# A change to a kernel

A Trainium2 kernel in raw Bass. Each change is traced through the code before it is run; then its result is given, and at the end why.

## The inputs

The reference program's inputs, by name, type and shape:

~~~text
x: float32 [8, 100, 256]
ctx_512: float32 [8, 361, 128]
L0_attn_Wk: float32 [256, 256]
L0_attn_bk: float32 [256]
L0_attn_Wv: float32 [256, 1024]
L0_attn_bv: float32 [1024]
L0_attn_Wf: float32 [1024, 256]
L0_attn_bf: float32 [256]
L0_xattn_Wq: float32 [256, 256]
L0_xattn_bq: float32 [256]
L0_xattn_Wk: float32 [128, 256]
L0_xattn_bk: float32 [256]
L0_xattn_Wv: float32 [128, 256]
L0_xattn_bv: float32 [256]
L0_ffn_W_shared: float32 [256, 256]
L0_ffn_b_shared: float32 [256]
L0_ffn_W_experts: float32 [8, 256, 256]
L0_ffn_b_experts: float32 [8, 256]
L0_ffn_W_router: float32 [8, 256]
L0_ffn_b_router: float32 [8]
L1_attn_w_qkv: float32 [768, 256]
L1_attn_w_proj: float32 [256, 256]
L1_attn_b_proj: float32 [256]
L1_xattn_Wq: float32 [256, 256]
L1_xattn_bq: float32 [256]
L1_xattn_Wk: float32 [128, 256]
L1_xattn_bk: float32 [256]
L1_xattn_Wv: float32 [128, 256]
L1_xattn_bv: float32 [256]
L1_xattn_Wo: float32 [256, 256]
L1_xattn_bo: float32 [256]
L1_ffn_centroids: float32 [8, 256]
L1_ffn_routing_bias: float32 [8]
L1_ffn_Wfc_r: float32 [8, 1024, 256]
L1_ffn_Wproj_r: float32 [8, 256, 1024]
L1_ffn_Wfc_sh: float32 [2, 1024, 256]
L1_ffn_Wproj_sh: float32 [2, 256, 1024]
L2_attn_w_qkv: float32 [256, 768]
L2_attn_b_qkv: float32 [768]
L2_attn_w_proj: float32 [256, 256]
L2_attn_b_proj: float32 [256]
L2_xattn_Wq: float32 [256, 1024]
L2_xattn_Wk: float32 [128, 1024]
L2_xattn_Wv: float32 [128, 1024]
L2_xattn_Wo: float32 [1024, 256]
L2_xattn_bo: float32 [256]
L2_ffn_w1_w: float32 [1024, 256]
L2_ffn_w1_s: float32 [1024]
L2_ffn_w2_w: float32 [1024, 256]
L2_ffn_w2_s: float32 [1024]
L2_ffn_h1_w: float32 [1024, 1024]
L2_ffn_h1_s: float32 [1024]
L2_ffn_h2_w: float32 [1024, 1024]
L2_ffn_h2_s: float32 [1024]
L2_ffn_w3_w: float32 [256, 1024]
L2_ffn_w3_s: float32 [256]
L3_attn_Wq: float32 [256, 256]
L3_attn_Wk: float32 [256, 64]
L3_attn_Wv: float32 [256, 64]
L3_attn_Wo: float32 [256, 256]
L3_xattn_Wq: float32 [256, 256]
L3_xattn_Wkv: float32 [512, 128]
L3_xattn_Wo: float32 [256, 256]
L3_ffn_gru_w_ih: float32 [3072, 256]
L3_ffn_gru_w_hh: float32 [3072, 1024]
L3_ffn_expr_w: float32 [1024, 256]
L3_ffn_ctx_w: float32 [1024, 256]
L3_ffn_ctx_b: float32 [1024]
L3_ffn_gate_w: float32 [8, 512, 256]
L3_ffn_up_w: float32 [8, 512, 256]
L3_ffn_down_w: float32 [8, 256, 512]
L3_ffn_shared_gate_w: float32 [512, 256]
L3_ffn_shared_up_w: float32 [512, 256]
L3_ffn_shared_down_w: float32 [256, 512]
~~~

## The kernel

This version passes the check below. Parts that the changes do not touch are left out, as marked.

~~~python
from contextlib import ExitStack, contextmanager
import numpy as np
import concourse.bass as bass
from concourse import mybir
F32 = mybir.dt.float32
I32 = mybir.dt.int32
BF16 = mybir.dt.bfloat16
ACT = mybir.ActivationFunctionType
ALU = mybir.AluOpType
AX = mybir.AxisListType.X
B, S, D, E = 8, 100, 256, 8
T = B * S
P = 128
C = D // P
NK, KR, KC = 361, 121, 3
# ... lines 16 to 66 left out
AT_PIECES = 0
# ... lines 68 to 76 left out
KINDS = dict(A=("first", "whole", "mixture", "turned", "cross"), B=("causal", "wide"), C=("band", "cross"))
ROUNDS = dict(causal=1, wide=8, first=1, whole=1, mixture=0, turned=1, cross=4, band=1)
TILES_OF = dict(causal=2, wide=8, first=2, whole=1, mixture=0, turned=1, cross=8, band=2)
MASKED_TILES = dict(causal=2, wide=0, first=2, whole=0, mixture=0, turned=0, cross=0, band=2)
SCALED = dict(causal=0, wide=8, first=0, whole=0, mixture=0, turned=1, cross=0, band=0)
PEAKS = dict(causal=0, wide=8, first=0, whole=1, mixture=0, turned=1, cross=0, band=0)
# ... lines 83 to 90 left out
        self.before, self.now = dict(d_evac=2, a_evac=2), {}
        self.lap, self.per, self.parity = None, {}, {"d": 0, "a": 0}
    def add(self, key, n=1):
# ... lines 94 to 120 left out
def build(nc, dram, out):
    with ExitStack() as ctx:
# ... lines 123 to 142 left out
        banks = ctx.enter_context(nc.psum_tensor("banks", [P, 8, 512], F32))
        turned = scratch("turned", (B, D * S))
# ... lines 145 to 197 left out
        earlier = arena[0:S, at_sort:at_sort + S]
# ... lines 199 to 212 left out
        whh = arena[:, AT_PIECES:AT_PIECES + 36864].bitcast(BF16).rearrange("p (u j c s n) -> p u j c s n", u=8, j=4, c=2, s=3)
# ... lines 214 to 224 left out
        hs_tops = state.bitcast(BF16).rearrange("p (i u r t) -> p i u r t", i=2, u=8, t=2)[:, :, :, :, 1]
# ... lines 226 to 233 left out
        gates_T = gru(2 * 384).rearrange("p (c m r) -> p c m r", c=2, m=12)
        pair_sum = gru(2 * 96).rearrange("p (c m b) -> p c m b", c=2, m=12)
        rest_sum = gru(2 * 64).rearrange("p (c m b) -> p c m b", c=2, m=8)
        pre = gru(2 * 64).rearrange("p (c m b) -> p c m b", c=2, m=8)
# ... lines 238 to 289 left out
        sorted_x = sorted_flat.rearrange("p (i w) -> p i w", i=ROW_RING)
        sorted_ids = sorted_flat.bitcast(I32).rearrange("p (i w) -> p i w", i=ROW_RING)[:, :, D:D + 1]
        assert 19200 + ROW_RING * (D + 1) <= 21400
        h3 = arena[:, 10240:13440].rearrange("p (f t) -> p f t", f=4)
        silu3 = arena[:, 13440:14240].rearrange("p (r t) -> p r t", r=2)
        at = 0
        def room(n, start=None):
            nonlocal at
            if start is not None:
                at = start
            a = arena[:, at:at + n]
            at += n
            return a
        def common(start):
            a = {}
            a["qA"] = room(4 * T, start).rearrange("p (c t) -> p c t", c=4)
            a["pT"] = room(H * KC * S)
            a["oT"] = room(8 * S)
            a["tops"] = room(4 * P)[0:S].rearrange("p (c n) -> p c n", c=4)
            a["sT"] = room(416)
            a["rec"] = room(13)
            a["R"] = room(416)
            return a
        mem = dict(A=common(WA_USED))
        here = mem["A"]
        here["ctx"] = room(B * NKP).rearrange("p (b k) -> p b k", b=B)
        here["vX"] = room(2 * KC * 512).rearrange("p (u c n) -> p u c n", u=2, c=KC)
        shared_at = at
        here["kS"] = room(4 * T).rearrange("p (c t) -> p c t", c=4)
        here["vA"] = room(2 * 1024).rearrange("p (u n) -> p u n", u=2)
        shared_end = at
        here["kX"] = room(3 * 4 * NK, shared_at).rearrange("p (u c k) -> p u c k", u=3, c=4)
        assert at <= shared_end
        ybv = room(D, shared_end)
        yq = room(4)
        yk = room(4)
        k1 = room(2 * C * NK).rearrange("p (u c k) -> p u c k", u=2, c=C)
        v1 = room(2 * KC * D).rearrange("p (u c n) -> p u c n", u=2, c=KC)
        P1 = here["pT"][0:S, 4000:4000 + 2 * NKP].rearrange("p (u k) -> p u k", u=2)
        gates4 = room(2 * P)[0:S].rearrange("p (g b e) -> p g b e", g=2, b=4)
        gT = room(2 * S).rearrange("p (g s) -> p g s", g=2)
        f_b4 = room(D)
        bf_row = room(D)[0:1]
        bo_row = room(D)[0:1]
        xbv = room(D)
        rtb = room(E)
        abv = room(8)
        ak = room(4)
        assert at <= ARENA, at
        mem["B"] = here = {}
        here["ctx"] = room(B * NKP, WB_USED).rearrange("p (b k) -> p b k", b=B)
        vbv = room(D)
        xbo_row = room(D)[0:1]
        cbq = room(4)
        cbk = room(4)
        here["tops"] = room(4 * P)[0:S].rearrange("p (c n) -> p c n", c=4)
        here["vC"] = room(2 * 512).rearrange("p (u n) -> p u n", u=2)
        here["sT"] = room(416)
        here["rec"] = room(13)
        here["R"] = room(416)
        here["oT"] = room(4 * S)
        oTw = room(8 * S)
        here["pT"] = room(H * S)
        pTw = room(2 * 2 * KC * S).rearrange("p (u i n) -> p u i n", u=2, i=2)
        Pw = room(4 * 2 * NKP)[0:S].rearrange("p (u i k) -> p u i k", u=4, i=2)
        kW = room(4 * NK).rearrange("p (u k) -> p u k", u=4)
        vW = room(2 * KC * 1024).rearrange("p (u c n) -> p u c n", u=2, c=KC)
        qk = room(2 * 8 * 4 * S).rearrange("p (g c t) -> p g c t", g=2, c=8)
        assert at <= AT_WORK2, at
        mem["C"] = common(WB_N + WC_N)
        here = mem["C"]
        here["kS"] = room(T)
        turn = room(2 * 8 * S).rearrange("p (u n) -> p u n", u=2)
        vS = room(B * P).rearrange("p (b n) -> p b n", b=B)
        wo_by_kv = room(4 * D, 36000).rearrange("p (c n) -> p c n", c=4)
        assert at <= ARENA, at
        here["kX"] = room(3 * 4 * NK, 0).rearrange("p (u c k) -> p u c k", u=3, c=4)
        here["vX"] = room(2 * KC * 512).rearrange("p (u c n) -> p u c n", u=2, c=KC)
        here["ctx"] = room(B * NKP).rearrange("p (b k) -> p b k", b=B)
        assert 7168 <= at - B * NKP and at <= AT_WC, at
# ... lines 370 to 376 stand in the diff
            "picked", "placed", "tiles_known", "zero_set", "xt_full", "xt_evac", "y_ready",
            "l_zero", "l_sorted", "l_held", "l_up0", "l_up1", "l_up2", "l_down0", "l_down1", "l_down2", "l_shared",
            "l_px0", "l_px1", "l_px2", "l_py0", "l_py1", "l_back0", "l_back1", "l_back2", "l_back3",
            "l_const", "l_scales", "l_x", "l_xb", "l_wv", "l_wf", "l_wa", "l_wb", "l_wc", "l_rb", "l_w2", "l_s0", "l_s1",
            "l_s2", "l_s3", "l_w3", "l_gru0", "l_gru1", "l_cw", "l_h0", "l_h1", "l_gu", "l_dn", "l_ew", "l_seen", "l_expr", "e_out0", "e_out1", "multiplied", "summed", "squared", "split", "l_split0", "l_split1", "l_split2", "split_out0", "split_out1",
            "o_turn", "l_out")
        sem = {name: ctx.enter_context(nc.semaphore(name)) for name in names}
        block = ctx.enter_context(nc.Block())
        RING = {"d": 4, "a": 6}
        MARK = {}
        UNIT = {}
        def load_of(stage, t):
            return 16 * (stage * sum(k % 3 == t % 3 for k in range(PAIR_TILES + 1)) + t // 3 + 1)
        def rows_of(stage, t, ring):
            return 16 * (stage * sum(k % ring == t % ring for k in range(PAIR_TILES)) + t // ring + 1)
        def kind_of(ph, i):
            return KINDS[ph][i // B] if 0 <= i < B * len(KINDS[ph]) else None
        def before(table, ph, i, own=0):
            n = own
            for p, kinds in KINDS.items():
                if p == ph:
                    return n + sum(table[kinds[m // B]] for m in range(i))
                n += B * sum(table[k] for k in kinds)
        def norms_before(ph, s, g):
            return 2 * sum(len(kinds) + 1 for p, kinds in KINDS.items() if p < ph) + 2 * s + g
        def next_at(ph):
            return items_of(ph) - 3, 1
        def items_of(ph):
            return B * len(KINDS[ph])
        def columns_of(b, n=1):
            return slice(b * S, (b + n) * S)
        def is_soon(ph, s):
            return s > 0 and out_lag(KINDS[ph][s - 1]) == 2
        def group_slot(ph, s, g):
            return B * s + 4 * g - 3 + (1 if is_soon(ph, s) else 0)
        def out_lag(kind):
            return 0 if kind == "mixture" else 2 if kind in ("turned", "first") else 1
        def unit_of(key):
            e, k = UNIT[key]
            return banks[:, 6 + e, :], "m_full%d" % e, "m_evac%d" % e, k
        def stored(i):
            return 16 * (i // 2 + 1)
        def drain_units(i, r):
            return {(15, r): range(3 * r, 3 * r + 3), (16, 0): range(12, 15), (16, 1): range(15, 18), (16, 2): range(18, 21), (16, 3): range(21, 24)
                    }.get((i, r), ())
        def gate_of(m):
            return 1 - m // 12, m % 12 // 4, m % 4
        def staged_at(m):
            c, g, k = gate_of(m)
            return staged[c][:, 4 * g + k]
        early_h = block_of(WB_USED, 8, HALF)
        def early_units(i, r):
            return {(38, 1): (0,), (38, 3): (1,), (39, 0): (2,), (39, 1): (3,), (39, 2): (4,), (39, 3): (5,), (40, 0): (6, 7)}.get((i, r), ())
        def key_chunk(c):
            return slice(120 * c, 120 * c + KR)
        EXACT = ((0, 121), (121, 241), (241, 361))
        def strip(j):
            return slice(32 * j, 32 * j + 32)
        def wa(name, *k):
            return cut(WA, AT_WA, name, *k)
        def wb(name, *k):
            return cut(WB, AT_WB, name, *k)
        def wc(name, *k):
            return cut(WC, AT_WC, name, *k)
        def like(dst, src):
            return src if len(dst.shape) == 2 else src.rearrange("p (a b) -> p a b", a=dst.shape[1])
        @block.tensor
        def _(pe):
            n = Count(pe, sem)
            def open_unit(ring):
                n.wait(ring + "_evac", n.got(ring + "_evac") - 1)
                bank = RING[ring] + n.parity[ring]
                n.parity[ring] ^= 1
                return banks[:, bank, :], n.add(ring + "_evac")
            def evacuated(ring, unit=None):
                n.wait(ring + "_evac", n.got(ring + "_evac") if unit is None else unit)
            def full(ring, last):
                last.then_inc(sem[ring + "_full"], 1)
                n.add(ring + "_full")
            def turn_rows(ring, src, chunks):
# ... lines 457 to 510 left out
            def group_work(ph, i, r):
                part = slice(r * P, (r + 1) * P)
                for s, kind in enumerate(KINDS[ph]):
                    for g in range(2):
# ... lines 515 to 518 left out
                        if kind == "band":
# ... lines 520 to 530 left out
                            if at_ == 1:
                                project_group(ph, ("q", r, 0), wc("wq", C)[:, :, part], s, g)
                                project_group(ph, ("q", r, 1), wc("wqs", C)[:, :, part], s, g)
                        if kind in ("first", "causal"):
# ... lines 535 to 538 left out
                            if at_ == 1:
                                project_group(ph, ("q", r), wq[:, :, part], s, g)
                        if kind == "wide" and at_ >= 0 and (at_, r) >= (0, 2) and (at_, r) < (2, 0):
                            lo, hi = ((0, 2), (2, 4), (4, 5), (5, 6), (6, 7), (7, 8))[4 * at_ + r - 2]
                            for c in range(lo, hi):
# ... lines 544 to 546 left out
                        if kind == "turned" and at_ == 1:
                            project_group(ph, ("q", r) if r < 2 else ("k", r - 2), wa("s_wqkv", C)[:, :, part], s, g)
# ... lines 549 to 670 left out
            def key_rows(ph, i, t):
# ... lines 672 to 676 left out
                if kind == "whole":
                    wait("sc_free", before(ROUNDS, ph, i + 1))
                    for c, (lo, hi) in enumerate(EXACT):
                        last = nc.tensor.transpose(banks[0:hi - lo, 4, columns_of(c)], P1[:, i % 2, lo:hi], ident[0:S, 0:S])
                elif kind == "turned":
# ... lines 682 to 726 left out
            def weighted_values(ph, i):
# ... lines 728 to 730 left out
                if kind == "turned":
# ... lines 732 to 735 left out
                elif kind == "whole":
                    need(ph, "vX", i, 1)
                    u, full_ = open_m(ph, "pv", i)
                    for c, (lo, hi) in enumerate(EXACT):
                        last = nc.tensor.matmul(u[0:S, 0:D], pT[0:hi - lo, columns_of(c)], v1[0:hi - lo, i % 2, c, :],
# ... lines 741 to 765 left out
            def out_product(ph, i):
# ... lines 767 to 776 left out
                elif kind == "turned":
# ... lines 778 to 814 left out
            def wide_step(ph, i, r, e):
# ... lines 816 to 832 left out
                if 0 <= p < 8 * B:
# ... lines 834 to 838 left out
                    for jj in range(2):
                        for c, (lo, hi) in enumerate(EXACT):
                            last = nc.tensor.transpose(banks[0:hi - lo, 4 + jj, columns_of(c)], Pw[:, p % 4, jj, lo:hi], ident[0:S, 0:S])
# ... lines 842 to 848 left out
                if 0 <= p - 1 < 8 * B:
# ... lines 850 to 856 left out
                    for c, (lo, hi) in enumerate(EXACT):
                        for jj in range(2):
                            head = 2 * u + jj
                            last = nc.tensor.matmul(wide_out[0][64 * jj:64 * jj + 64, columns_of(u % 4)],
                                                    vW[0:hi - lo, j % 2, c, 64 * head:64 * head + 64],
                                                    pTw[0:hi - lo, (p - 1) % 2, jj, columns_of(c)], start=c == 0, stop=c == KC - 1,
# ... lines 863 to 867 left out
            def stream(ph):
                for i in range(-3, items_of(ph) + 2):
# ... lines 870 to 881 left out
                    for r in range(4):
# ... lines 883 to 898 left out
                        if now in ("whole", "turned") and r == 1:
# ... lines 900 to 921 left out
                        if kind_of(ph, i - 2) == "turned" and r == 1:
# ... lines 923 to 929 left out
                        if kind_of(ph, i - 2) == "turned" and r == 2:
# ... lines 931 to 934 left out
                        if then in ("turned", "causal") and r == 2:
# ... lines 936 to 1036 left out
            evacuated("a")
            for b in range(1, B):
                shared_row(b)
            MARK["shared1_down"] = n.value("d_full", n.got("d_evac"))
            turn_pairs(0, 0)
            ups = []
            RING["a"] = 2
            for t in range(PAIR_TILES + 1):
                if t + 1 < PAIR_TILES:
                    turn_pairs(0, t + 1)
                if t < PAIR_TILES:
                    ups.append(pairs_up(t))
                if t >= 1:
                    pairs_down(t - 1, ups[t - 1])
            RING["a"] = 6
            pe.wait_ge(sem["l_up%d" % shared_slot], load_of(0, PAIR_TILES))
            features(up_w[shared_slot], range(16))
            evacuated("a")
            pe.wait_ge(sem["l_down%d" % shared_slot], load_of(0, PAIR_TILES))
            down(h0T, down_w[shared_slot], 8)
            pe.wait_ge(sem["l_wb"], 16 * 4)
            pe.wait_ge(sem["l_ctxs"], 32)
            stream("B")
            pe.wait_ge(sem["l_w2"], 32)
            for q, (f, half) in enumerate(TWO_HALVES):
                if q == 2:
                    turn_rest("B")
                all_features("a", [(w1[:, kk, f * P:(f + 1) * P], XNT[:, kk, :]) for kk in range(C)], half)
                all_features("d", [(w2[:, kk, f * P:(f + 1) * P], XNT[:, kk, :]) for kk in range(C)], half)
            evacuated("d")
            MARK["slots"] = []
            for i in range(16):
                source = h0T if i < 8 else h1T
                if i == 8:
                    evacuated("a")
                pe.wait_ge(sem["l_s%d" % (i % 4)], 16 * (i // 4 + 1))
                for half in range(2):
                    k = all_features("a", [(slots[i % 4][:, kk, :], source[:, kk, :]) for kk in range(8)], half)
                MARK["slots"].append(n.value("a_evac", k))
            evacuated("a")
            pe.wait_ge(sem["l_w3"], 32)
            down(h0T, w3, 8)
            pe.wait_ge(sem["l_wc"], 16)
            pe.wait_ge(sem["l_ctxs"], 48)
            pe.wait_ge(sem["l_wo"], 16 * 24)
            stream("C")
            turn_rest("C")
            def input_gates(units):
                for v, m in enumerate(units):
                    c, g, k = gate_of(m)
                    ring = "ad"[v % 2]
                    u, _ = open_unit(ring)
                    for kk in range(C):
                        last = nc.tensor.matmul(u[:, 0:4 * S], wih[c][:, kk, g, k, :], XNT[:, kk, columns_of(4, 4)],
                                                start=kk == 0, stop=kk == C - 1)
                    full(ring, last)
            def expressions(i):
                rows = min(P, T - i * P)
                for q, ring in enumerate("ad"):
                    u, _ = open_unit(ring)
                    for kk in range(C):
                        last = nc.tensor.matmul(u[0:rows, :], XNT[:, kk, i * P:i * P + rows], ew[:, kk, 512 * q:512 * q + 512],
                                                start=kk == 0, stop=kk == C - 1)
                    full(ring, last)
            MARK["xw"] = {key: n.value(key, n.got(key)) for key in ("d_evac", "a_evac")}
            input_gates(range(12))
            pe.wait_ge(sem["l_cw"], 32)
            pe.wait_ge(sem["zeroed"], 1)
            u, k = open_unit("d")
            for j in range(4):
                for kk in range(C):
                    nc.tensor.matmul(u[32 * j:32 * j + 32, 0:256], mean[:, kk, :], cw[:, kk, 256 * j:256 * j + 256],
                                     start=kk == 0, stop=False, skip_group_check=True)
                last = nc.tensor.matmul(u[32 * j:32 * j + 32, 0:256], ones8, cb[0:1, 256 * j:256 * j + 256],
                                        start=False, stop=True, skip_group_check=True)
            full("d", last)
            MARK["h0"] = n.value("d_evac", n.got("d_evac"))
            pe.wait_ge(sem["l_ew"], 16)
            for i in range(TILES):
                expressions(i)
# ... lines 1117 to 1127 stand in the diff
                pe.wait_ge(sem["picked"], lap + 1)
                chosen_l = work_l[:, 11, 0, :]
                nc.tensor.matmul(banks[0:ROWS, bank, 0:E], earlier_l, chosen_l, start=True, stop=True, skip_group_check=True)
                nc.tensor.matmul(banks[0:ROWS, bank, E:2 * E], ones[0:ROWS, 0:ROWS], chosen_l, start=True, stop=True, skip_group_check=True
# ... lines 1132 to 1142 stand in the diff
                for i in range(2):
                    step_of(i, 4 * t + 2 * i)
            for lap in range(1, LAPS):
                with pe.Fori(0, LAP // 2 - 1) as t:
                    for i in range(2):
                        step_of(i, 4 * t + (2 * LAP * lap + 2 * i))
                for i in range(2):
                    step_of(i, 2 * LAP * lap + 2 * (LAP - 2) + 2 * i)
                    if i == 0:
                        rank_lap(lap, 4)
            def penalty_sum():
                pe.wait_ge(sem["pen_in"], 1)
                nc.tensor.matmul(banks[0:S, 3, 0:1], ones[0:ROWS, 0:S], pen[0:ROWS, 8:9], start=True, stop=True).then_inc(sem["pen_full"], 1)
            def gated_up(t):
                pairs_ready(1, t)
                for u_, ring in enumerate("ad"):
                    u, k = open_unit(ring)
                    for f in range(4):
                        for kk in range(C):
                            last = nc.tensor.matmul(u[:, f * P:f * P + P], gate_up_w[t % 3][:, u_, kk, f * P:f * P + P], pair_xT[:, t % 2, kk, :],
                                                    start=kk == 0, stop=kk == C - 1, skip_group_check=True)
                    full(ring, last)
                MARK["up1"].append(n.value("d_full", k))
                return k
            def gated_down(t, k):
                evacuated("d", k)
                pe.wait_ge(sem["l_down%d" % (t % 3)], load_of(1, t))
                u, k = open_unit("d")
                for f in range(4):
                    last = nc.tensor.matmul(u[:, 0:D], pair_h[:, t % 2, f, :], small_down_w[t % 3][:, f, :], start=f == 0, stop=f == 3)
                full("d", last)
                MARK["down1"].append(n.value("d_full", k))
            def gated_features(i):
                for u_ in range(2):
                    f = i // 2
                    all_features("a", [(shared_gu[:, u_, kk, f * P:(f + 1) * P], XNT[:, kk, :]) for kk in range(C)], i % 2)
            pe.wait_ge(sem["l_gu"], 16)
            for i in range(7):
                gated_features(i)
            rank_lap(LAPS, 2)
            gated_features(7)
            def held_rows(batches):
                for b in batches:
                    tokens("d", [(h3[:, f, columns_of(b)], held_down[:, f, :]) for f in range(4)], D)
            pe.wait_ge(sem["l_held"], 16)
            pe.wait_ge(sem["prod_done"], 7)
            held_rows(range(4))
            pe.wait_ge(sem["prod_done"], 8)
            held_rows(range(4, 5))
            evacuated("a")
            turn_pairs(1, 0)
            ups = []
            for t in range(PAIR_TILES + 1):
                if t + 1 < PAIR_TILES:
                    turn_pairs(1, t + 1)
                if t < PAIR_TILES:
                    ups.append(gated_up(t))
                if t == 11:
                    penalty_sum()
                if t >= 1:
                    gated_down(t - 1, ups[t - 1])
            held_rows(range(5, B))
        @block.scalar
        def _(act):
            n = Count(act, sem)
            def take():
                n.next("a_full")
                bank = RING["a"] + n.parity["a"]
                n.parity["a"] ^= 1
                n.add("a_evac")
                return banks[:, bank, :]
            def evac(dst, rows, cols, func=ACT.Copy, scale=1.0):
                nc.scalar.activation(dst, like(dst, take()[0:rows, 0:cols]), func, scale=scale).then_inc(sem["a_evac"], 1)
            def taken(*key):
                u, full_, evac_, value = unit_of(key)
                act.wait_ge(sem[full_], value)
                return u, evac_
            def evacuate(dst, rows, cols, *key, func=ACT.Copy, bias=0.0, scale=1.0):
                u, evac_ = taken(*key)
                nc.scalar.activation(dst, u[0:rows, 0:cols], func, bias=bias, scale=scale).then_inc(sem[evac_], 1)
            def group_work(ph, i, r):
                qA = mem[ph].get("qA")
                for s, kind in enumerate(KINDS[ph]):
                    for g in range(2):
# ... lines 1227 to 1242 left out
                        if kind == "wide" and at_ >= 0 and (at_, r) >= (0, 2) and (at_, r) < (2, 0):
                            lo, hi = ((0, 2), (2, 4), (4, 5), (5, 6), (6, 7), (7, 8))[4 * at_ + r - 2]
                            for c in range(lo, hi):
# ... lines 1246 to 1254 left out
                        if kind == "turned" and at_ == 1:
# ... lines 1256 to 1286 left out
            def values_of(ph, i, half):
                lo, hi, rows = ((0, 2, 120), (2, 3, KR))[half]
                u, evac_ = taken(ph, "vX", i, half)
                dst = mem[ph]["vX"][0:rows, i % 2, lo:hi, :].rearrange("p c (h e) -> p c h e", h=H)[:, :, :, 0:HD]
                nc.scalar.activation(dst, u[0:rows, 0:(hi - lo) * D].rearrange("p (c h e) -> p c h e", h=H, e=HD), ACT.Copy
# ... lines 1292 to 1340 left out
            def stream(ph):
                nc.scalar.preload_act_table(ACT.Exp)
                for i in range(-3, items_of(ph) + 2):
# ... lines 1344 to 1351 left out
                    for r in range(4):
                        if now in ("first", "band", "causal") and r < 2:
                            exponentials(ph, i, r)
                        if then in ("whole", "turned") and r == 0:
                            row_exponentials(ph, i + 1)
                        if now in ("whole", "turned") and r == 1:
# ... lines 1358 to 1378 left out
                        if past == "turned" and r == 0:
# ... lines 1380 to 1383 left out
                        if kind_of(ph, i - 2) == "turned" and r == 1:
# ... lines 1385 to 1398 left out
                        if then in ("first", "turned") and r == 2:
# ... lines 1400 to 1452 left out
            act.wait_ge(sem["xw0"], 16)
# ... lines 1454 to 1459 left out
            act.wait_ge(sem["xw1"], 16)
# ... lines 1461 to 1463 left out
            def half_of(i, c, at_):
                k = 2 * i + c + 1
                act.wait_ge(sem["pre"], at_(4, k))
                nc.scalar.activation(rz[:, c], pre[:, c], ACT.Sigmoid).then_inc(sem["rz_done"], 1)
                nc.scalar.activation(omz[:, c], pre[:, c, 4:8], ACT.Sigmoid, scale=-1.0)
                act.wait_ge(sem["n_in"], at_(4, k))
                nc.scalar.activation(cand[:, c], t1[:, c], ACT.Tanh).then_inc(sem["n_done"], 1)
# ... lines 1471 to 1526 left out
        def _(dve):
            n = Count(dve, sem)
            steps = [0]
            def step(ins):
                steps[0] += 1
                ins.then_inc(sem["v_step"], 1)
                dve.wait_ge(sem["v_step"], steps[0])
# ... lines 1534 to 1541 left out
                dve.sem_clear(sem["v_step"])
# ... lines 1543 to 1546 left out
                    dve.sem_clear(sem["v_step"])
                    steps[0] = 0
            def take():
                n.next("d_full")
                bank = RING["d"] + n.parity["d"]
                n.parity["d"] ^= 1
                n.add("d_evac")
                return banks[:, bank, :]
# ... lines 1555 to 1627 left out
            def rotated(dst, key, scale, shift):
                rotations[0] += 1
                turn_c, turn_s = turn[:, rotations[0] % 2, 0:4 * S], turn[:, rotations[0] % 2, 4 * S:]
                for part, (name, t) in enumerate((("cos", turn_c), ("sin", turn_s))):
                    u, _ = taken(*key, part)
                    table = cst(name).unsqueeze(1).to_broadcast([P, 4, S])
                    emptied_now(nc.vector.scalar_tensor_tensor(kernel_rows(t, 4), kernel_rows(u, 4), scale, table, ALU.mult, ALU.mult),
                                *key, part)
# ... lines 1636 to 1697 left out
            def divided(ph, i):
# ... lines 1699 to 1705 left out
                elif kind != "turned":
# ... lines 1707 to 1780 left out
            def stream(ph):
                for i in range(-3, items_of(ph) + 2):
# ... lines 1783 to 1788 left out
                    for r in range(4):
# ... lines 1790 to 1809 left out
                        if then == "turned" and r == 1:
# ... lines 1811 to 1831 left out
                        if kind_of(ph, i - 2) == "turned" and r == 2:
# ... lines 1833 to 1923 left out
            def pair_tiles(stage, between=lambda t: None):
                def turned(t):
                    dve.wait_ge(sem["xt_full"], stage * PAIR_TILES + t + 1)
                    nc.vector.tensor_copy(pair_xT[:, t % 2].rearrange("p k t -> p (k t)"), banks[:, t % 2, 0:D]).then_inc(sem["xt_evac"], 1)
                turned(0)
                for t in range(PAIR_TILES + 1):
                    if t + 1 < PAIR_TILES:
                        turned(t + 1)
# ... lines 1932 to 1984 left out
                if q == 2:
                    n.add("a_evac", 4)
                n.next("a_evac")
                emptied(nc.vector.scalar_tensor_tensor(h0T[:, f, half * HALF:(half + 1) * HALF], take()[:, 0:HALF],
                                                       s2[:, 1, f:f + 1], silu2[:, q % 2, :], ALU.mult, ALU.mult))
            n.add("a_evac", 32)
            def split_weights(v):
                x, y = split_in[v % 3], split_out[v % 2].rearrange("p (c s g n) -> p s c g n", c=2, s=3, g=3)
                tops = x.bitcast(BF16).rearrange("p (g c n t) -> p c g n t", g=3, c=2, t=2)[:, :, :, :, 1]
                whole = x.rearrange("p (g c n) -> p c g n", g=3, c=2)
                dve.wait_ge(sem["l_split%d" % (v % 3)], 64 * (v // 3 + 1))
                if v >= 2:
                    dve.wait_ge(sem["split_out%d" % (v % 2)], 16 * (v // 2))
                for c in range(2):
                    nc.vector.tensor_copy(y[:, 0, c], tops[:, c])
                for c in range(2):
                    last = nc.vector.tensor_tensor(whole[:, c], whole[:, c], tops[:, c], ALU.subtract)
                step(last)
                for c in range(2):
                    nc.vector.tensor_copy(y[:, 1, c], tops[:, c])
                for c in range(2):
                    last = nc.vector.tensor_tensor(y[:, 2, c], whole[:, c], tops[:, c], ALU.subtract)
                last.then_inc(sem["split"], 1)
            for v in range(32):
                split_weights(v)
            dve.wait_ge(sem["l_w3"], 32)
            for b in range(B):
                xs = X[:, b * D:(b + 1) * D]
                emptied(nc.vector.tensor_tensor(y2[0:S, b % 2, :], take()[0:S, 0:D], w3s[0:S, :], ALU.mult))
                own()
                step(nc.vector.tensor_tensor(xs, xs, y2[0:S, b % 2, :], ALU.add))
                statistics(b)
            signal("set_open")
            stream("C")
            phase_over()
            norm_rest("C")
            n.wait("a_evac", n.got("a_evac"))
            step(nc.vector.memset(mean[:, :, :], 0.0))
            for kk in range(C):
                last = nc.vector.tensor_reduce(mean[:, kk, 0:B], XNT[:, kk, :].rearrange("p (b s) -> p b s", b=B), AX, ALU.add)
            step(last)
            nc.vector.tensor_scalar(mean[:, :, :], mean[:, :, :], 1.0 / S, None, ALU.mult).then_inc(sem["zeroed"], 1)
            def input_gates(units):
                for m in units:
                    emptied(nc.vector.tensor_copy(staged_at(m), take()[:, 0:4 * S].rearrange("p (b s) -> p b s", b=4)))
            def split_state(i, c):
                whole = lambda part: hs[:, i, 4 * c:4 * c + 4, B * part:B * part + B]
                tops = lambda part: hs_tops[:, i, 4 * c:4 * c + 4, B * part:B * part + B]
                step(nc.vector.tensor_tensor(whole(1), whole(0), tops(0), ALU.subtract))
                nc.vector.tensor_tensor(whole(2), whole(1), tops(1), ALU.subtract).then_inc(sem["h_turned"], 1)
            step(nc.vector.memset(state, 0.0))
            dve.wait_ge(sem["xw0"], 16)
            input_gates(range(1, 12, 2))
            emptied(nc.vector.transpose(hs[:, 1].rearrange("p u r -> p (u r)"), take()[:, 0:256]))
            own()
            for c in range(2):
                split_state(1, c)
            signal("h_new", 2)
            for j in range(2):
                signal("l_h%d" % j, 64)
            for i in range(TILES):
                rows = min(P, T - i * P)
                if i >= 2:
                    dve.wait_ge(sem["e_out%d" % (i % 2)], 16 * (i // 2))
                evac(expr_out[0:rows, i % 2, 512:1024], rows, 512)
            dve.wait_ge(sem["xw1"], 16)
            input_gates(range(13, 24, 2))
            n.add("a_evac", 12 + TILES)
            own()
            n.wait("a_evac", n.got("a_evac"))
            for i in range(2):
                nc.vector.tensor_copy(xin[i][:, 1, 0], staged[0][:, :, :, i]).then_inc(sem["l_x%d" % i], 16)
            settle()
            dve.sem_clear(sem["v_step"])
            steps[0] = 0
            def by_batch(a):
                return a.rearrange("p m (g b) -> p m g b", g=2)
            def step_of(i, at_):
                for c in range(2):
                    k = 2 * i + c + 1
# ... lines 2065 to 2076 stand in the diff
                    nc.vector.tensor_tensor(by_batch(t1[:, c]), by_batch(t1[:, c]), x_of(8, 12), ALU.add).then_inc(sem["n_in"], 1)
                    step(nc.vector.tensor_tensor(zh[:, c], rz[:, c, 4:8], hs[:, 1 - i, us, 0:B], ALU.mult))
                    dve.wait_ge(sem["n_done"], at_(4, k))
                    step(nc.vector.tensor_tensor(cand[:, c], cand[:, c], omz[:, c], ALU.mult))
                    step(nc.vector.tensor_tensor(hs[:, i, us, 0:B], cand[:, c], zh[:, c], ALU.add))
                    split_state(i, c)
                dve.wait_ge(sem["l_h%d" % i], at_(64, 64))
                for c in range(2):
                    last = nc.vector.transpose(h_rows[:, i, c, :].rearrange("p (b k) -> p b k", b=B),
                                               hs[:, i, 4 * c:4 * c + 4, 0:B].rearrange("p k b -> p b k"))
                last.then_inc(sem["h_new"], 2)
            def settled():
                settle()
                dve.sem_clear(sem["v_step"])
                steps[0] = 0
            def dots_of(k, chunk, at_):
                into = prod[at_]
                if k < 3:
                    x, y = ((expr, expr), (expr, seen), (seen, seen))[k]
                    last = nc.vector.tensor_tensor(into, x, y, ALU.mult)
                    if k == 1:
                        last.then_inc(sem["expr_used"], 1)
                        settle()
                    else:
                        step(last)
                    dst = dots[:, (1, 2, 0)[k], chunk, :]
                    m = E
                    last = nc.vector.tensor_reduce(dst, into[:, 0:m * ED].rearrange("p (o e d) -> p o e d", o=1, d=ED), AX, ALU.add)
                else:
                    pair_products(k - 2, at_)
                    pair_sums(k - 2, chunk, at_)
            def pair_products(s_, at_):
                m = E - s_
                step(nc.vector.tensor_tensor(prod[at_][:, 0:m * ED], seen[:, 0:m * ED], seen[:, s_ * ED:], ALU.mult))
            def pair_sums(s_, chunk, at_):
                m = E - s_
                nc.vector.tensor_reduce(gram[:, chunk, s_:s_ + (m - 1) * (E + 1) + 1:E + 1],
                                        prod[at_][:, 0:m * ED].rearrange("p (o e d) -> p o e d", o=1, d=ED), AX, ALU.add)
            def lap_tables():
                rank = cst("rank")[0:ROWS, :]
                causal = cst("causal")[0:ROWS, :]
                step(nc.vector.tensor_scalar(earlier_l, causal[:, 0:ROWS], -1.0, None, ALU.is_lt))
                later = gram.rearrange("p c q -> p (c q)")[:, 0:S]
                step(nc.vector.tensor_scalar(later, causal, -1.0, None, ALU.is_gt))
                step(nc.vector.tensor_reduce(ids_f[:, 0:1], later, AX, ALU.add))
                step(nc.vector.tensor_scalar(ids_f[:, 1:2], ids_f[:, 0:1], float(T - ROWS), None, ALU.add))
                step(nc.vector.tensor_scalar(ids_f[:, 0:1], ids_f[:, 0:1], float(-ROWS), None, ALU.add))
                step(nc.vector.tensor_scalar(base_l, rank, -float(CAP), float(E * CAP), ALU.mult, ALU.add))
                one = rank[0:1]
                nc.vector.tensor_scalar(count_l[:, 4], one, -float(CAP), float(E * CAP), ALU.mult, ALU.add)
                nc.vector.tensor_tensor(below_l, one.unsqueeze(1).to_broadcast([1, E, E]), one.unsqueeze(2).to_broadcast([1, E, E]), ALU.is_gt)
                nc.vector.tensor_scalar(steps_l, one, -float(P), float(E * P), ALU.mult, ALU.add)
                for k in range(3):
                    last = nc.vector.tensor_scalar(tile_no_l[:, k * E:k * E + E], one, -1.0, float(E * (k + 1)), ALU.mult, ALU.add)
                step(last)
            def nearer_roots():
                y, t, z = roots_l[:, 0], roots_l[:, 1], roots_l[:, 2]
                step(nc.vector.tensor_tensor(t, y, y, ALU.mult))
                step(nc.vector.tensor_tensor(t, t, z, ALU.mult))
                step(nc.vector.tensor_scalar(t, t, -0.5, 1.5, ALU.mult, ALU.add))
                step(nc.vector.tensor_tensor(y, y, t, ALU.mult))
            def first_roots(x):
                y, z = roots_l[:, 0], roots_l[:, 2]
                step(nc.vector.tensor_scalar(z, x, 1e-30, None, ALU.max))
                step(nc.vector.tensor_scalar(y.bitcast(I32), z.bitcast(I32), 1, None, ALU.arith_shift_right))
                step(nc.vector.tensor_scalar(y.bitcast(I32), y.bitcast(I32), -1.0, float(0x5F3759DF), ALU.mult, ALU.add))
                nearer_roots()
            def last_roots(x):
                nearer_roots()
                nearer_roots()
                step(nc.vector.tensor_tensor(roots_l[:, 1], x, roots_l[:, 0], ALU.mult))
            def norms_of(chunk):
                first_roots(dots[:, 0:2, chunk, :])
                last_roots(dots[:, 0:2, chunk, :])
            def inverses_of(chunk):
                w = lambda i: work_l[:, i]
                inv = r_inv[:, chunk, :]
                step(nc.vector.tensor_scalar(w(2), roots_l[:, 1, 0], 1e-12, None, ALU.max))
                step(nc.vector.reciprocal(w(3), w(2)))
                step(nc.vector.tensor_copy(inv, w(3)))
# ... lines 2157 to 2193 left out
            def lap_placed(lap, bank):
                dve.wait_ge(sem["ranked"], lap)
                step(nc.vector.tensor_tensor(place_l, banks[0:ROWS, bank, 0:E], base_l, ALU.add))
                step(nc.vector.tensor_tensor(base_l, base_l, banks[0:ROWS, bank, E:2 * E], ALU.add))
# ... lines 2198 to 2209 left out
            dve.wait_ge(sem["xw1"], 32)
# ... lines 2211 to 2335 left out
        def _(pool):
            steps = [0]
            def step(ins):
                steps[0] += 1
                ins.then_inc(sem["g_step"], 1)
                pool.wait_ge(sem["g_step"], steps[0])
            def norm_group(ph, s, g):
                for part, (lo, hi) in enumerate(((4 * g, 4 * g + 3), (4 * g + 3, 4 * g + 4))):
                    pool.wait_ge(sem["known"], 2 * norms_before(ph, s, g) + part + 1)
                    x, y, t = stats[:, lo:hi, 7], rstd[:, lo:hi], rstd[:, B + lo:B + hi]
# ... lines 2346 to 2350 left out
                    for b in range(lo, hi):
# ... lines 2352 to 2375 left out
            for lo, hi in ((ident[:, 16:17], ident[:, 48:49]), (kone[:, :], ident[:, 80:81]), (kone[:, :], ident[:, 112:113])):
                step(nc.gpsimd.tensor_tensor(kone[:, :], lo, hi, ALU.add))
# ... lines 2378 to 2447 left out
        def _(sp):
# ... lines 2449 to 2483 left out
            turned_rows = turned.rearrange("b (c p s) -> b p c s", c=C, p=P)
            turned_back = turned.rearrange("b (s d) -> b s d", s=S)
# ... lines 2486 to 2595 left out
            sp.dma_start(mem["B"]["ctx"], ctx_rows).then_inc(sem["l_ctxs"], 16)
# ... lines 2597 to 2621 left out
            whh_rows = dram["whh"].rearrange("(v q) (j c o n) -> v q j c o n", v=4, j=4, c=2, o=4)
            def load_split(v):
                ub, j_out = v // 4, v % 4
                if v >= 2:
                    sp.wait_ge(sem["split"], max(v - 2, 1))
                for j in range(4):
                    sp.dma_start(split_in[v % 3][32 * j:32 * j + 32], whh_rows[ub % 4, :, j, ub // 4, j_out, :]).then_inc(sem["l_split%d" % (v % 3)], 16)
# ... lines 2629 to 2640 left out
            def load_whh_part(ub, j):
                sp.dma_start(whh[:, ub, j].rearrange("p c s n -> p (c s n)"), whh_parts[4 * ub + j]).then_inc(sem["l_whh"], 16)
            def load_whh(blocks):
                for ub in blocks:
                    for j in range(4):
                        load_whh_part(ub, j)
# ... lines 2647 to 2693 left out
            late = [(ub, j) for ub in (1, 2, 3, 7) for j in range(4)]
            for i in range(TILES):
# ... lines 2696 to 2699 left out
                for ub, j in late[16 * i // TILES:16 * (i + 1) // TILES]:
                    if (ub, j) == (7, 0):
                        sp.wait_ge(sem["xw0"], 32)
                        sp.wait_ge(sem["xw1"], 16)
                        for k in range(2):
                            load_x(k, k, cells=((0, 0), (0, 1), (1, 1)))
                    load_whh_part(ub, j)
# ... lines 2707 to 2718 left out
            def transfers_of(row, i, at_, more=True):
                sp.wait_ge(sem["n_in"], at_(4, 2 * i + 2))
                if more:
                    load_x(row, i, 1)
                sp.wait_ge(sem["h_new"], at_(4, 2 * i + 4))
# ... lines 2724 to 2755 left out
            sp.wait_ge(sem["h_new"], 2 * S + 2)
# ... lines 2757 to 2760 left out
            sp.wait_ge(sem["h_turned"], 2 * S + 2)
# ... lines 2762 to 2803 left out
def layouts(a):
# ... lines 2805 to 2847 left out
    return dict(
# ... lines 2849 to 2856 left out
        whh=g(t("gru_w_hh")), wih=g(t("gru_w_ih")), ctx_w=rows_first(t("ctx_w").T), ctx_b=t("ctx_b")[None],
# ... lines 2858 to 2868 left out
~~~

## The check

Each version is built for the chip and then run in the instruction-level simulator with its race detector on. The run must end, and the outputs must be finite and agree with the reference within bounds. A version can fail by a data race, a semaphore race, a deadlock, NaN or inf, wrong values, a read of memory that it has not written, or a refusal by the build. The simulator fills memory that was never written with NaN and refuses most reads of bytes that still belong to an earlier tile.

## Change 1, to the kernel above

~~~diff
--- before.py
+++ after.py
@@ -370,7 +370,7 @@
         names = (
             "d_full", "d_evac", "a_full", "a_evac",
             "xn", "root_in", "root_out", "gate_d", "gate_e", "turn0", "turn1", "v_step", "a_step", "silu", "phase", "raw",
-            "gates0", "gates1", "pre", "rz_done", "n_in", "n_done", "h_new", "h_turned", "xw0", "xw1", "l_x0", "l_x1", "l_whh",
+            "gates0", "gates1", "new0", "pre", "rz_done", "n_in", "n_done", "h_new", "h_turned", "xw0", "xw1", "l_x0", "l_x1", "l_whh",
             "pen_in", "pen_full", "ranked", "seen_used", "expr_used", "scored", "zeroed", "l_xnr", "l_src", "l_fill", "l_tops", "l_pv0", "l_pv1", "l_fin0", "l_fin1", "l_fin2", "l_fin3", "l_pz0", "l_pz1", "l_pz2", "l_pz3", "l_pz4", "l_pz5", "l_pz6", "prod_done",
             "m_full0", "m_full1", "m_evac0", "m_evac1", "sc_full", "sc_free", "t_full", "t_masked", "t_free", "t_free_d", "ln", "known", "rotated", "set_open", "set_done", "y_set", "psum_set", "g_step", "peaks", "scaled", "divided", "gelu", "gates_ready", "doubled",
             "l_ctxs", "l_wo", "l_wa0", "l_small",
@@ -1117,11 +1117,12 @@
             input_gates(range(12, 24))
             evacuated("a")
             evacuated("d")
-            def gates(i, c, blocks, opens=False):
+            def gates(i, c, blocks, opens=False, lo=0, hi=384):
+                bank = 5 if lo else 2 * c + i
                 for ub in blocks:
                     for part in range(3):
                         for j in range(4):
-                            last = nc.tensor.matmul(banks[32 * j:32 * j + 32, 2 * c + i, 0:384], hs_tops[:, 1 - i, ub, :], whh[:, ub, j, c, part, :],
+                            last = nc.tensor.matmul(banks[32 * j:32 * j + 32, bank, 0:hi - lo], hs_tops[:, 1 - i, ub, :], whh[:, ub, j, c, part, lo:hi],
                                                     start=opens and ub == blocks[0] and part == 0, stop=ub == 7 and part == 2, skip_group_check=True)
                 return last
             def rank_lap(lap, bank):
@@ -1132,11 +1133,13 @@
                                  ).then_inc(sem["ranked"], 1)
             def step_of(i, turned):
                 pe.wait_ge(sem["h_turned"], turned + 1)
-                gates(i, 0, (0, 1, 2, 3), opens=True)
-                gates(i, 1, (0, 1), opens=True)
+                gates(i, 0, (0, 1, 2, 3), opens=True, hi=256)
+                gates(i, 0, (0, 1, 2, 3), opens=True, lo=256)
+                gates(i, 1, (0, 1, 2), opens=True)
                 pe.wait_ge(sem["h_turned"], turned + 2)
-                gates(i, 0, (4, 5, 6, 7)).then_inc(sem["gates0"], 1)
-                gates(i, 1, (2, 3))
+                gates(i, 0, (4, 5, 6, 7), hi=256).then_inc(sem["gates0"], 1)
+                gates(i, 0, (4, 5, 6, 7), lo=256).then_inc(sem["new0"], 1)
+                gates(i, 1, (3,))
                 gates(i, 1, (4, 5, 6, 7)).then_inc(sem["gates1"], 1)
             pe.wait_ge(sem["l_whh"], 16 * 32)
             with pe.Fori(0, LAP // 2) as t:
@@ -2065,12 +2068,18 @@
                     us = slice(4 * c, 4 * c + 4)
                     x_of = lambda lo, hi: xin[i][:, :, c, lo:hi, :].rearrange("p g m b -> p m g b")
                     dve.wait_ge(sem["gates%d" % c], at_(2, i + 1))
-                    step(nc.vector.transpose(gates_T[:, c].rearrange("p m r -> p (m r)"), banks[:, 2 * c + i, 0:384]))
-                    nc.vector.tensor_tensor(pair_sum[:, c], gates_T[:, c, :, 0:B], gates_T[:, c, :, B:2 * B], ALU.add)
+                    turned = lambda lo, hi: nc.vector.transpose(gates_T[:, c, lo:hi].rearrange("p m r -> p (m r)"), banks[:, 5 if lo else 2 * c + i, 0:32 * (hi - lo)])
+                    both = lambda lo, hi: nc.vector.tensor_tensor(pair_sum[:, c, lo:hi], gates_T[:, c, lo:hi, 0:B], gates_T[:, c, lo:hi, B:2 * B], ALU.add)
+                    step(turned(0, 12 if c else 8))
+                    both(0, 12 if c else 8)
                     if c == 0:
                         dve.wait_ge(sem["l_x%d" % i], at_(64, 64))
                     step(nc.vector.tensor_tensor(by_batch(rest_sum[:, c]), by_batch(gates_T[:, c, 0:8, 2 * B:3 * B]), x_of(0, 8), ALU.add))
                     nc.vector.tensor_tensor(pre[:, c], pair_sum[:, c, 0:8], rest_sum[:, c], ALU.add).then_inc(sem["pre"], 1)
+                    if c == 0:
+                        dve.wait_ge(sem["new0"], at_(2, i + 1))
+                        step(turned(8, 12))
+                        step(both(8, 12))
                     step(nc.vector.tensor_tensor(hn[:, c], pair_sum[:, c, 8:12], gates_T[:, c, 8:12, 2 * B:3 * B], ALU.add))
                     dve.wait_ge(sem["rz_done"], at_(4, k))
                     step(nc.vector.tensor_tensor(t1[:, c], rz[:, c, 0:4], hn[:, c], ALU.mult))
~~~

### Trace

1. The hunks, in order.
- Hunk 1: adds semaphore `new0`.
- Hunk 2: `gates` gains `lo`, `hi`; output bank is `5 if lo else 2 * c + i`, columns `0:hi - lo`, moving operand `whh[..., lo:hi]`.
- Hunk 3: TensorE `step_of` splits c=0 into columns 0:256 (bank i) and 256:384 (bank 5), signals `new0`, and moves block 2 of c=1 ahead of the second `h_turned` wait.
- Hunk 4: VectorE transposes m 0:8 for c=0 first, then after `new0` transposes bank 5 into `gates_T[:, 0, 8:12]` and sums into `pair_sum[:, 0, 8:12]`.

2. Shapes. `whh` holds 36864 fp32 words = 73728 bf16; 73728 / (8·4·2·3) = 384 for n, so `lo:hi` = 0:256 and 256:384 are in range. Outputs are 256, 128 or 384 fp32 columns, each within one bank of 512. `gates_T` is 768 / (2·12) = 32 wide in r: `turned(0, 8)` moves 256 columns, `turned(8, 12)` moves 128 from `banks[:, 5, 0:128]`, `turned(0, 12)` moves 384. `pair_sum` has b = 192 / 24 = 8 = B. Each transpose takes one PSUM input on VectorE and writes SBUF. One more semaphore on a list of roughly 150 names stays under the 256 on the core, of which some are reserved.

3. Accumulation flags. `start=opens and ub == blocks[0] and part == 0` is true once per j, and each j writes its own quadrant `32 * j:32 * j + 32`. Bank 5 gets four starts at ub=0, then accumulates ub 1..7. Bank i gets its own starts. For c=1, blocks (0,1,2), (3,), (4..7) cover 0..7 once, starting at ub=0. The Trainium skill, "PSUM — Partial Sum Buffer", states that a start clears bits only in its own bank and quadrants, so the three groups leave one another alone.

4. Block 2 of c=1 moved earlier. It reads `hs_tops[:, 1 - i, 2]`. `split_state(i, c)` writes u = `4 * c:4 * c + 4` and increments `h_turned` once per call, so `turned + 1` covers u 0..3. Block 2 lies in that range; block 3 now follows `turned + 2`, which is later than needed.

5. Counts on `new0`. One increment per TensorE step, beside `gates0`, and the wait uses the same `at_(2, i + 1)`: step s (from 0) needs s + 1, so 1 at the first step, 51 at s=50, 100 at s=99. The waits `turned + 1` = 2s + 1 show `h_turned` running on across laps. `at_` and any clear of `gates0` lie in lines left out; `new0` appears in no printed clear. Can increment s + 2 arrive before the wait for s + 1? It follows `h_turned` ≥ 2s + 4, which VectorE raises after passing that wait, so the count cannot overrun.

6. Deadlock? TensorE at step s waits for `h_turned` ≥ 2s + 1 and 2s + 2, both produced in VectorE step s − 1 (the prelude for s=0 gives 1 and 2). It then raises `gates0`, `new0`, `gates1` with no further wait. VectorE waits on `new0` only for step s. No cycle forms.

7. Bank 5 is shared by both parities: can step s + 1 overwrite it before step s is read? The first write at step s + 1 follows `pe.wait_ge(sem["h_turned"], turned + 1)` = 2s + 3. That value comes from `split_state(i, 0)` of VectorE step s, issued after `step(turned(8, 12))` has waited for the transpose to complete. For s=0: read done, `h_turned` reaches 3, then TensorE step 1 writes. The read itself follows `new0`, attached to the last matmul into bank 5, and matmuls complete in program order. Both directions are closed.

8. Bank collisions. While VectorE reads bank i after `gates0`, TensorE writes bank 5 and bank 2 + i. While VectorE reads bank 5, TensorE in `step_of` writes bank 2 + i, or waits. Bank i is next written at step s + 2. No pair meets in one bank.

9. Other users of bank 5. `RING = {"d": 4, "a": 6}` puts ring d on banks 4 and 5. Before the loop, `evacuated("d")` waits for every d unit, so the first write into bank 5 follows the last evacuation. Inside the loops `rank_lap(lap, 4)` uses bank 4. After the loops `gated_features` uses ring a, `rank_lap(LAPS, 2)` bank 2, and `held_rows` opens ring d. Is the last read of bank 5 ordered before that? `rank_lap` waits on `picked` and `held_rows` on `prod_done`; their increments lie in lines left out. The second d unit waits for the first one's `d_evac`, raised by VectorE after the loop. If the first unit lands in bank 5 it rests on those two waits; the printed lines show no violation.

10. VectorE neighbours, new block. `turned(8, 12)` writes `gates_T[:, 0, 8:12]`. Earlier readers in this step, `both(0, 8)` and the `rest_sum` add, touch m 0:8 only. The previous reader is the `hn` add of step s − 1, wrapped in `step`. `both(8, 12)` reads after `step(turned(8, 12))`, and the `hn` add reads `pair_sum[:, 0, 8:12]` after `step(both(8, 12))`. Each read-after-write has a semaphore wait, which the Trainium skill, "VectorE: DVE Perf Modes", names as removing the stale read on one engine.

11. The unstepped instructions. `both(0, 8)` carries no increment; its reader, the `pre` add, comes after the `step` on the `rest_sum` add, a later instruction on a strict FIFO queue, and that VectorE page names an intervening op or a semaphore as removing the stale read. The `pre` add reads `pair_sum[:, c, 0:8]`, disjoint from the write of `both(8, 12)`. For c=1, `both(0, 12)` precedes the same stepped add, then `hn`. Every m of `pair_sum` and `gates_T` is written before its first read at s=0.

12. `v_step` counts. Each step of i adds two more `step` calls, so `steps[0]` grows by four per trip. `step` waits on the running Python count, and the printed `settled()` clears `v_step` and resets `steps[0]`, so the values track themselves. The loop that calls it is left out.

13. Late binding. `turned` and `both` are called within the iteration that defines them, so c and i are current. The name `turned` is local to this `step_of` and shadows nothing read there.

14. Values. Columns 0:256 are m 0..7 (r and z), 256:384 are m 8..11 (n); a 32×32 block transpose of 128 columns fills m 8:12 with the same data as before. The order of ub within each group is unchanged, so the sums match.

15. Weighing. No certain fault was found. The possible ones, in order: an unordered first d unit in bank 5 after the loop (step 9), then handling of `new0` in lines left out (step 5). The riskiest new access is the reuse of bank 5 on every step, closed by `pe.wait_ge(sem["h_turned"], turned + 1)` following `step(turned(8, 12))`. The version is expected to pass.

Verdict before the run: it passes the check (chance of passing: 82 in 100).

### Result

The version passed the check. It also gave the right result on a Trainium2 chip.

## Why change 1 passed

A near version failed with a data race:

~~~text
PsumBankConflict: PSUM bank conflict (core 0): DVE READ(banks) and the earlier PE WRITE(banks) both use PSUM bank 0, partitions 0-31, and nothing orders them: the earlier instruction is PE instruction #6624 and engine DVE is only synchronized with PE instructions through #6591.
Prior Instruction I-8381 :  PE Matmult out=[dt.float32@banks_set+256:[[4096, 32], [1, 128]]] in=[dt.bfloat16@arena_set+56320:[[90880, 128], [1, 128]], dt.bfloat16@arena_set+90753:[[90880, 128], [2, 32]]] start_tensor_calc=False stop_tensor_calc=False tile_size=(128, 32) tile_position=(0, 0) 
[cut]
~~~

From that version to this one:

~~~diff
--- before.py
+++ after.py
@@ -1119,8 +1119,9 @@
             evacuated("d")
             def gates(i, c, blocks, opens=False, lo=0, hi=384):
+                bank = 5 if lo else 2 * c + i
                 for ub in blocks:
                     for part in range(3):
                         for j in range(4):
-                            last = nc.tensor.matmul(banks[32 * j:32 * j + 32, 2 * c + i, lo:hi], hs_tops[:, 1 - i, ub, :], whh[:, ub, j, c, part, lo:hi],
+                            last = nc.tensor.matmul(banks[32 * j:32 * j + 32, bank, 0:hi - lo], hs_tops[:, 1 - i, ub, :], whh[:, ub, j, c, part, lo:hi],
                                                     start=opens and ub == blocks[0] and part == 0, stop=ub == 7 and part == 2, skip_group_check=True)
                 return last
@@ -1133,9 +1134,10 @@
             def step_of(i, turned):
                 pe.wait_ge(sem["h_turned"], turned + 1)
-                gates(i, 0, (0, 1, 2, 3), opens=True)
+                gates(i, 0, (0, 1, 2, 3), opens=True, hi=256)
+                gates(i, 0, (0, 1, 2, 3), opens=True, lo=256)
                 gates(i, 1, (0, 1, 2), opens=True)
                 pe.wait_ge(sem["h_turned"], turned + 2)
-                gates(i, 0, (4, 5, 6, 7), lo=0, hi=256).then_inc(sem["gates0"], 1)
-                gates(i, 0, (4, 5, 6, 7), lo=256, hi=384).then_inc(sem["new0"], 1)
+                gates(i, 0, (4, 5, 6, 7), hi=256).then_inc(sem["gates0"], 1)
+                gates(i, 0, (4, 5, 6, 7), lo=256).then_inc(sem["new0"], 1)
                 gates(i, 1, (3,))
                 gates(i, 1, (4, 5, 6, 7)).then_inc(sem["gates1"], 1)
@@ -2067,5 +2069,5 @@
                     x_of = lambda lo, hi: xin[i][:, :, c, lo:hi, :].rearrange("p g m b -> p m g b")
                     dve.wait_ge(sem["gates%d" % c], at_(2, i + 1))
-                    turned = lambda lo, hi: nc.vector.transpose(gates_T[:, c, lo:hi].rearrange("p m r -> p (m r)"), banks[:, 2 * c + i, 32 * lo:32 * hi])
+                    turned = lambda lo, hi: nc.vector.transpose(gates_T[:, c, lo:hi].rearrange("p m r -> p (m r)"), banks[:, 5 if lo else 2 * c + i, 0:32 * (hi - lo)])
                     both = lambda lo, hi: nc.vector.tensor_tensor(pair_sum[:, c, lo:hi], gates_T[:, c, lo:hi, 0:B], gates_T[:, c, lo:hi, B:2 * B], ALU.add)
                     step(turned(0, 12 if c else 8))
~~~

The change lets VectorE start on the r and z columns of c=0 after `gates0` while TensorE is still accumulating the n columns. It holds because those n columns go to another bank: `bank = 5 if lo else 2 * c + i`, read back as `banks[:, 5 if lo else 2 * c + i, 0:32 * (hi - lo)]` only after the wait on `new0`.

The near version kept both parts in one bank, `banks[32 * j:32 * j + 32, 2 * c + i, lo:hi]`. The message names a TensorE write of 128 columns at `banks_set+256`, partitions 0-31 of bank 0, which is `gates(i, 0, (4, 5, 6, 7), lo=256, hi=384)` at i=0. VectorE is synchronized only through #6591 and the write is #6624, issued after the matmul that carries `gates0`. The message is cut before it prints the reader; by the code, `turned(0, 8)` is the one VectorE read of bank 0 between the waits on `gates0` and `new0`.

The columns were disjoint, 0:256 against 256:384, and that does not help. The Trainium skill, "PSUM — Partial Sum Buffer", states that two engines on one bank and quadrant collide on trn2 even at different addresses; the message applies the same rule.

A separate bank needs its own start, hence the added `opens=True, lo=256` call. In the original kernel `gates0` followed the last write into the bank.

The trace in hindsight. Step 8 decided it, by listing which bank TensorE writes while VectorE reads bank i; step 7 closed the reuse of bank 5.

Step 9 has one false sentence: "The second d unit waits for the first one's `d_evac`". `open_unit` waits for `n.got(ring + "_evac") - 1`, one less than `evacuated` does, so a unit waits for the one two before it, which used the same bank. One of the first two d units after the loop lands in bank 5, and either one rests on the waits on `picked` and `prod_done`. The numbers of steps 2 and 5 hold: the printed lists hold 148 names with `new0`, and step s + 1 waits for `h_turned` ≥ 2s + 4 before it raises `new0`.

Steps 5, 9 and 12 rested on left-out lines (`at_`, `picked`, `prod_done`, the loop around `settled()`). The passing run settles those doubts for the race detector, and the chip run gave the right result.

To carry over. When one PSUM result is split so that part is read earlier, list which bank and quadrant TensorE is still writing while the early read runs: disjoint columns of one bank collide. A part moved to its own bank needs its own start flag (or, by the PSUM page for trn2, a memset to 0 first and no start on any matmul) and a wait before that bank is written again.
